# A change to a kernel

A Trainium2 kernel in raw Bass. Each change is traced through the code before it is run; then its result is given, and at the end why.

## The inputs

From the reference program:

~~~python
kernel_name = 'mk_xattn_ffn_d1_seqx_r4_f09b31'
~~~

The reference program's inputs, by name, type and shape:

~~~text
x: float32 [32, 128, 1024]
ctx_4096: float32 [32, 128, 1024]
L0_ffn_A: float32 [64, 16, 1024]
L0_ffn_B: float32 [64, 1024, 16]
L0_ffn_Wr: float32 [64, 1024]
~~~

## The kernel

This version passes the check below. Parts that the changes do not touch are left out, as marked.

~~~python
import concourse.bass as bass
from concourse import mybir
from contextlib import ExitStack
import numpy as np
L = 128
D = 1024
ROWS = 32
CH = 512
NT = CH // L
HALF = L // 2
TOPK = int(2 * np.log(L))
assert TOPK == 9
EXPERTS, RANK, CHOSEN = 64, 16, 16
KR_ALL = EXPERTS * RANK
SCALING = 32.0 / RANK
NC = D // L
AWC = KR_ALL + EXPERTS
GROUPS = ((0, 512), (512, 800), (800, AWC))
LN_EPS = 1e-5
TAKEN = -3.0e38
PLAIN = ("ident", "corr_inv")
SPLIT = ("even_fwd", "even_fwd_v", "odd_fwd", "odd_fwd_v", "even_inv", "odd_inv")
# ... lines 23 to 43 left out
    return dict(ident=np.eye(L), corr_inv=inv, even_fwd=even, even_fwd_v=even_v, odd_fwd=odd,
                odd_fwd_v=odd_v, even_inv=even_inv, odd_inv=odd_inv)
# ... lines 46 to 53 left out
        hi = high_part(m[n])
        parts += [hi, high_part(m[n] - hi)]
    sign = np.where(np.arange(L) < HALF, 1.0, -1.0).astype(np.float32)[:, None]
    return plain, np.concatenate(parts, 1).astype(np.float32), sign
def build(nc: bass.Bass, x, ctx, a_t, wr_t, b_t, plain_c, split_c, sign_c, out):
    fp32 = mybir.dt.float32
    fp32r = mybir.dt.float32r
    ALU = mybir.AluOpType
    ACT = mybir.ActivationFunctionType
    stack = ExitStack()
    with stack:
        def sb(name, shape, dt=fp32):
            return stack.enter_context(nc.sbuf_tensor(name, shape, dt))
        def sem(name):
            return stack.enter_context(nc.semaphore(name))
        aw = [sb(f"aw_{p}", [L, NC, AWC], fp32r) for p in ("hi", "lo")]
        bt = [sb(f"bt_{p}", [L, NC, D], fp32r) for p in ("hi", "lo")]
        plain = sb("plain", [L, len(PLAIN), L])
        split = sb("split", [L, 2 * len(SPLIT), L], fp32r)
        sign = sb("sign", [L, 1])
        ident = plain[:, 0, :]
        corr_inv = plain[:, 1, :]
        def const(name):
            n = 2 * SPLIT.index(name)
            return split[:, n, :], split[:, n + 1, :]
        xa = sb("xa", [L, 2, D])
        c32 = sb("c32", [L, 2, CH])
        c_op = [sb(f"c_{p}", [L, CH], fp32r) for p in ("hi", "lo")]
        q_op = [sb(f"q_{p}", [L, CH], fp32r) for p in ("hi", "lo")]
        qf = sb("qf", [L, CH])
        qs = sb("qs", [L, CH])
        ke_r = sb("ke_r", [L, 2, CH])
        ke_i = sb("ke_i", [L, 2, CH])
        ko_r = sb("ko_r", [L, CH])
# ... lines 88 to 90 left out
        wt_op = [sb(f"wt_{p}", [L, CH], fp32r) for p in ("hi", "lo")]
        ze_op = wt_op
        zo_op = [sb(f"zo_{p}", [L, CH], fp32r) for p in ("hi", "lo")]
        we = sb("we", [L, CH])
        we_s = sb("we_s", [L, CH])
        wo = sb("wo", [L, CH])
        wo_s = sb("wo_s", [L, CH])
        res = sb("res", [L, 2, D])
        act_in = sb("act_in", [L, D])
        t_op = [sb(f"t_{p}", [L, NC, L], fp32r) for p in ("hi", "lo")]
# ... lines 101 to 120 left out
        out_scale = sb("out_scale", [L, 1])
        bank = [stack.enter_context(nc.psum_tensor(f"bank{b}", [L, 512], fp32)) for b in range(8)]
        P_H = bank[0:3]
        P_Y = bank[0:2]
        P_T = bank[3:5]
        P_KO, P_OUT = bank[3], bank[4]
        P_WT = P_WE = bank[5]
        P_Q = P_WO = bank[6]
        P_KE = P_CORR = bank[7]
        stage = [res[:, 0, :], res[:, 1, :], act_in[:, :]]
        jobs = [(split_c[:, 0:D], D, split[:, :, :].rearrange("p n l -> p (n l)")[:, 0:D], None),
                (split_c[:, D:], 2 * len(SPLIT) * L - D,
                 split[:, :, :].rearrange("p n l -> p (n l)")[:, D:], None)]
        jobs += [(a_t[c * L:(c + 1) * L, :], KR_ALL, aw[0][:, c, 0:KR_ALL], aw[1][:, c, 0:KR_ALL])
                 for c in range(NC)]
        jobs += [(wr_t.rearrange("(c p) e -> p c e", p=L), NC * EXPERTS, aw[0][:, :, KR_ALL:], aw[1][:, :, KR_ALL:])]
        jobs += [(b_t[c * L:(c + 1) * L, :], D, bt[0][:, c, :], bt[1][:, c, :]) for c in range(NC)]
        def staged(n):
            v = stage[n % 3][:, 0:jobs[n][1]]
            return v.rearrange("p (c e) -> p c e", e=EXPERTS) if jobs[n][1] == NC * EXPERTS and jobs[n][3] is not None else v
        const_in = sem("const_in")
        staged_in = [sem(f"staged_in{n}") for n in range(3)]
        x_in = [sem(f"x_in{p}") for p in range(2)]
        c_in = [sem(f"c_in{p}") for p in range(2)]
        q_swapped, ke_doubled, ko_doubled = sem("q_swapped"), sem("ke_doubled"), sem("ko_doubled")
        we_swapped, wo_swapped = sem("we_swapped"), sem("wo_swapped")
        stored = [sem(f"stored{p}") for p in range(2)]
        zeroed = sem("zeroed")
        q_lo, c_lo, q_terms, e_terms, o_terms = (sem(n) for n in ("q_lo", "c_lo", "q_terms", "e_terms", "o_terms"))
        ze_lo, zo_lo, w_ready, half_kept = (sem(n) for n in ("ze_lo", "zo_lo", "w_ready", "half_kept"))
        ln1, ln2, rstd1, rstd2 = (sem(n) for n in ("ln1", "ln2", "rstd1", "rstd2"))
        hi_staged = sem("hi_staged")
        q_hi, q_full, c_hi, wt_hi, q_out, ke_out, ko_out = (
            sem(n) for n in ("q_hi", "q_full", "c_hi", "wt_hi", "q_out", "ke_out", "ko_out"))
        t_hi, we_out, wo_out, ze_hi, zo_hi, w_exp, ln_out, gate_exp = (
            sem(n) for n in ("t_hi", "we_out", "wo_out", "ze_hi", "zo_hi", "w_exp", "ln_out", "gate_exp"))
        lo_staged = sem("lo_staged")
        mv1, mv2, wt_lo, t_lo, zc, ze, zo, marked8, w_summed, x2 = (
            sem(n) for n in ("mv1", "mv2", "wt_lo", "t_lo", "zc", "ze", "zo", "marked8", "w_summed", "x2"))
        gates_marked, gated, result = (sem(n) for n in ("gates_marked", "gated", "result"))
        ln1_step, ln2_step, top_step, gate_step = (sem(n) for n in ("ln1_step", "ln2_step", "top_step", "gate_step"))
        wt_mm, q_mm, ke_mm, t_mm, we_mm, wo_mm, corr_mm, ko_mm, out_mm, h_mm, y_mm = (
            sem(n) for n in ("wt_mm", "q_mm", "ke_mm", "t_mm", "we_mm", "wo_mm", "corr_mm", "ko_mm", "out_mm",
                             "h_mm", "y_mm"))
        def after(eng, s, n):
            if not (isinstance(n, int) and n <= 0):
                eng.wait_ge(s, n)
# ... lines 168 to 176 left out
        def iterations(eng, body):
            def peeled(i):
                body(i // 2, i % 2, i < ROWS, 1 <= i <= ROWS, i >= 2, i + 1 < ROWS)
            for i in (0, 1):
                peeled(i)
            with eng.Fori(1, ROWS // 2 - 1) as m:
                body(m, 0, True, True, True, True)
                body(m, 1, True, True, True, True)
            for i in range(ROWS - 2, ROWS + 2):
                peeled(i)
        block = stack.enter_context(nc.Block())
        @block.sync
        def _(sp):
            sp.dma_start(plain[:, :, :], plain_c.rearrange("p (n l) -> p n l", l=L)).then_inc(const_in, 16)
            sp.dma_start(sign[:, :], sign_c).then_inc(const_in, 16)
            def stage_in(n):
                if n >= 3:
                    sp.wait_ge(hi_staged, n - 2)
                    after(sp, lo_staged, n - 4)
                sp.dma_start(staged(n), jobs[n][0]).then_inc(staged_in[n % 3], 16)
            def load_x(row, k):
                sp.dma_start(xa[:, k, :], x[bass.ds(row, 1), :, :].rearrange("a p d -> (a p) d")).then_inc(x_in[k], 16)
            def load_c(row, s):
                sp.dma_start(c32[:, s, :], ctx[bass.ds(row, 1), :, s * CH:(s + 1) * CH]
                             .rearrange("a p d -> (a p) d")).then_inc(c_in[s], 16)
            load_x(0, 0)
            load_c(0, 0)
            stage_in(0)
            stage_in(1)
            load_c(0, 1)
            for n in range(2, len(jobs)):
                stage_in(n)
            def body(m, k, att, back, ffn, more):
                i = 2 * m + k
                if isinstance(m, int):
# ... lines 212 to 214 left out
                for s in range(2):
                    u = 2 * i + s
                    v = u - 1
                    if att:
                        sp.wait_ge(q_out, u + 1)
                        after(sp, zc, u)
                        sp.dma_start(qs[1:HALF, :], qf[HALF + 1:L, :]).then_inc(q_swapped, 16)
                        sp.dma_start(qs[HALF + 1:L, :], qf[1:HALF, :]).then_inc(q_swapped, 16)
                        sp.wait_ge(ke_out, u + 1)
                        sp.dma_start(ke_r[HALF + 1:L, s, :], ke_r[1:HALF, s, :]).then_inc(ke_doubled, 16)
# ... lines 225 to 238 left out
                    if att:
                        sp.wait_ge(ko_out, u + 1)
                        sp.dma_start(ko_r[HALF:L, :], ko_r[0:HALF, :]).then_inc(ko_doubled, 16)
                        sp.dma_start(ko_i[0:HALF, :], ko_i[HALF:L, :]).then_inc(ko_doubled, 16)
                    if s == 0 and more:
                        after(sp, x2, 2 * i)
                        after(sp, half_kept, i)
                        load_x(next_row, 1 - k)
                    if s == 1 and ffn:
                        sp.wait_ge(result, 2 * (i - 1))
                        sp.dma_start(out[bass.ds(done_row, 1), :, :].rearrange("a p d -> (a p) d"),
                                     res[:, k, :]).then_inc(stored[k], 16)
            iterations(sp, body)
            for k in range(2):
                sp.wait_ge(stored[k], 16 * (ROWS // 2))
        @block.tensor
        def _(pe):
            def three(dst, st, mv_, start, stop):
                nc.tensor.matmul(dst, st[0], mv_[0], start=start, stop=False)
                nc.tensor.matmul(dst, st[0], mv_[1], start=False, stop=False)
                return nc.tensor.matmul(dst, st[1], mv_[0], start=False, stop=stop)
            def pair(t):
                return t[0][:, :], t[1][:, :]
            def transposes(lo):
                for h in range(2):
                    for c in range(NC // 2):
                        last = nc.tensor.transpose(P_T[h][:, c * L:(c + 1) * L],
                                                   act_in[:, (4 * h + c) * L:(4 * h + c + 1) * L], ident)
                    last.then_inc(t_mm, 1)
            def h_group(g, j):
                lo, hi = GROUPS[g]
                for c in range(NC):
                    if g == 2 and c % 4 == 0:
                        pe.wait_ge(t_hi, 4 * j + c // 4 + 1)
                        pe.wait_ge(t_lo, 4 * j + c // 4 + 1)
                    last = three(P_H[g][:, 0:hi - lo], (t_op[0][:, c, :], t_op[1][:, c, :]),
                                 (aw[0][:, c, lo:hi], aw[1][:, c, lo:hi]), c == 0, c == NC - 1)
                last.then_inc(h_mm, 1)
            def y_half(h, j):
                for c in range(NC):
                    if h == 0 and c % 4 == 0:
                        pe.wait_ge(t_hi, 4 * j + c // 4 + 3)
                        pe.wait_ge(t_lo, 4 * j + c // 4 + 3)
                    last = three(P_Y[h][:, :], (t_op[0][:, c, :], t_op[1][:, c, :]),
                                 (bt[0][:, c, h * 512:(h + 1) * 512], bt[1][:, c, h * 512:(h + 1) * 512]),
                                 c == 0, c == NC - 1)
                last.then_inc(y_mm, 1)
            pe.wait_ge(const_in, 32)
            pe.wait_ge(hi_staged, len(jobs))
            pe.wait_ge(lo_staged, len(jobs) - 2)
            def body(m, k, att, back, ffn, more):
                i = 2 * m + k
                j = i - 2
                for s in range(2):
                    u = 2 * i + s
                    v = u - 1
                    prev = back if s == 0 else att
                    if prev:
                        pe.wait_ge(w_ready, v + 1)
                        after(pe, we_out, v)
                        for t in range(NT):
                            last = nc.tensor.transpose(P_WT[:, t * L:(t + 1) * L], w[:, t, :], ident)
                        last.then_inc(wt_mm, 1)
                    if att:
                        pe.wait_ge(q_hi, u + 1)
                        pe.wait_ge(q_lo, u + 1)
                        after(pe, wo_out, u - 1)
                        three(P_Q[:, :], const("even_fwd"), pair(q_op), True, True).then_inc(q_mm, 1)
                        pe.wait_ge(c_hi, u + 1)
                        pe.wait_ge(c_lo, u + 1)
                        three(P_KE[:, :], const("even_fwd_v"), pair(c_op), True, True).then_inc(ke_mm, 1)
                    if ffn:
                        if s == 0:
                            pe.wait_ge(ln_out, j + 1)
                        else:
                            pe.wait_ge(gated, 3 * (j + 1))
                        after(pe, ko_out, u if att else 2 * ROWS)
                        after(pe, x2, v if prev else 2 * ROWS)
                        transposes(s)
                    if prev:
                        pe.wait_ge(wt_hi, v + 1)
                        pe.wait_ge(wt_lo, v + 1)
                        three(P_WE[:, :], const("even_fwd"), pair(wt_op), True, True).then_inc(we_mm, 1)
                        if att:
                            pe.wait_ge(q_out, u + 1)
                        three(P_WO[:, :], const("odd_fwd"), pair(wt_op), True, True).then_inc(wo_mm, 1)
                    if ffn and s == 0:
                        after(pe, result, 2 * j)
                        h_group(2, j)
# ... lines 328 to 330 left out
                    if att:
# ... lines 332 to 337 left out
                        if not ffn:
                            after(pe, ko_out, u)
                        three(P_KO[:, :], const("odd_fwd_v"), pair(c_op), True, True).then_inc(ko_mm, 1)
                    if prev:
                        pe.wait_ge(ze_hi, v + 1)
                        pe.wait_ge(ze_lo, v + 1)
                        pe.wait_ge(zo_hi, v + 1)
                        pe.wait_ge(zo_lo, v + 1)
                        if not ffn:
                            after(pe, x2, v)
                        three(P_OUT[:, :], const("even_inv"), pair(ze_op), True, False)
                        three(P_OUT[:, :], const("odd_inv"), pair(zo_op), False, True).then_inc(out_mm, 1)
                    if ffn and s == 0:
                        h_group(0, j)
                    if ffn and s == 1:
                        y_half(1, j)
            iterations(pe, body)
        @block.scalar
        def _(act):
            def copy(dst, src):
                return nc.scalar.activation(dst, src, ACT.Copy)
            def norm(dst, src, n):
                return nc.scalar.activation(dst, src, ACT.Identity, bias=shift[:, n:n + 1], scale=rstd[:, n:n + 1])
            def split_c_hi(u, s, i):
                act.wait_ge(c_in[s], 16 * (i + 1))
                after(act, ko_mm, u)
                copy(c_op[0][:, :], c32[:, s, :]).then_inc(c_hi, 1)
            def split_q_hi(u, s, i, k):
                act.wait_ge(ln1, i + 1)
                after(act, corr_mm, u)
                xs = xa[:, k, s * CH:(s + 1) * CH]
                norm(qf[:, :], xs, 0).then_inc(q_full, 1)
                norm(q_op[0][:, :], xs, 0).then_inc(q_hi, 1)
            for n, (_, _, hi, lo) in enumerate(jobs):
                act.wait_ge(staged_in[n % 3], 16 * (n // 3 + 1))
                copy(hi, staged(n)).then_inc(hi_staged, 1)
            split_c_hi(0, 0, 0)
            split_q_hi(0, 0, 0, 0)
            def body(m, k, att, back, ffn, more):
                i = 2 * m + k
                j = i - 2
                for s in range(2):
                    u = 2 * i + s
                    v = u - 1
                    prev = back if s == 0 else att
                    if prev:
                        act.wait_ge(wt_mm, v + 1)
                        after(act, out_mm, v)
                        copy(wt_op[0][:, :], P_WT[:, :]).then_inc(wt_hi, 1)
                    if att:
                        act.wait_ge(q_mm, u + 1)
                        copy(qf[:, :], P_Q[:, :]).then_inc(q_out, 1)
                        act.wait_ge(ke_mm, u + 1)
                        after(act, e_terms, u - 1)
                        copy(ke_r[:, s, :], P_KE[:, :])
                        copy(ke_i[HALF:L, s, :], P_KE[HALF:L, :]).then_inc(ke_out, 1)
                    if ffn:
                        for h in range(2):
                            act.wait_ge(t_mm, 4 * j + 2 * s + h + 1)
                            if h == 0:
                                if s == 0:
                                    after(act, y_mm, 2 * j)
                                else:
                                    act.wait_ge(h_mm, 3 * (j + 1))
                            copy(t_op[0][:, 4 * h:4 * h + 4, :].rearrange("p c l -> p (c l)"), P_T[h][:, :])\
                                .then_inc(t_hi, 1)
                    if prev:
                        act.wait_ge(we_mm, v + 1)
                        after(act, ze_lo, v)
                        copy(we[:, :], P_WE[:, :]).then_inc(we_out, 1)
                        act.wait_ge(wo_mm, v + 1)
                        after(act, zo_lo, v)
                        copy(wo[:, :], P_WO[:, :]).then_inc(wo_out, 1)
                        act.wait_ge(ze, v + 1)
                        copy(ze_op[0][:, :], we[:, :]).then_inc(ze_hi, 1)
                        act.wait_ge(zo, v + 1)
                        copy(zo_op[0][:, :], wo[:, :]).then_inc(zo_hi, 1)
                    if ffn and s == 0:
                        act.wait_ge(gates_marked, j + 1)
                        nc.scalar.activation(g_exp[:, :], P_H[2][:, GROUPS[2][1] - GROUPS[2][0] - EXPERTS:
                                                                 GROUPS[2][1] - GROUPS[2][0]],
                                             ACT.Exp, bias=g_neg[:, :]).then_inc(gate_exp, 1)
                    if att:
                        act.wait_ge(marked8, u + 1)
                        for t in range(NT):
                            last = nc.scalar.activation(w[:, t, :], P_CORR[:, t * L:(t + 1) * L], ACT.Exp,
                                                        bias=neg_max[:, t:t + 1])
                        last.then_inc(w_exp, 1)
                        act.wait_ge(ko_mm, u + 1)
                        after(act, o_terms, u)
                        copy(ko_r[:, :], P_KO[:, :])
                        copy(ko_i[HALF:L, :], P_KO[HALF:L, :]).then_inc(ko_out, 1)
                    if att and (s == 0 or more):
                        split_c_hi(u + 1, 1 - s, i + s)
                        split_q_hi(u + 1, 1 - s, i + s, k if s == 0 else 1 - k)
                    if s == 1 and back:
                        act.wait_ge(ln2, i)
                        after(act, t_mm, 4 * (j + 1))
                        norm(act_in[:, :], res[:, 1 - k, :], 1).then_inc(ln_out, 1)
            iterations(act, body)
        @block.gpsimd
        def _(pool):
# ... lines 440 to 450 left out
            def scale_and_shift(n, row, ready, rooted, done):
                alone(pool, ready, row + 1)
                nc.gpsimd.tensor_scalar(rstd[:, n:n + 1], mv[:, n, 1:2], LN_EPS, 1.0, ALU.add, ALU.mult)\
                    .then_inc(rooted, 1)
                pool.wait_ge(rooted, 2 * row + 1)
                tt(rstd[:, n:n + 1], rstd[:, n:n + 1], minus_half[:, :], ALU.pow).then_inc(rooted, 1)
                alone(pool, rooted, 2 * row + 2)
                nc.gpsimd.tensor_scalar(shift[:, n:n + 1], mv[:, n, 0:1], -1.0, rstd[:, n:n + 1],
                                        ALU.mult, ALU.mult).then_inc(done, 1)
# ... lines 460 to 462 left out
            def body(m, k, att, back, ffn, more):
                i = 2 * m + k
                j = i - 2
                for s in range(2):
                    u = 2 * i + s
                    v = u - 1
                    prev = back if s == 0 else att
                    if att:
                        pool.wait_ge(q_swapped, 32 * (u + 1))
                        pool.wait_ge(ke_doubled, 32 * (u + 1))
                        tt(qf[:, :], qf[:, :], ke_r[:, s, :], ALU.mult)
                        tt(qs[:, :], qs[:, :], ke_i[:, s, :], ALU.mult).then_inc(q_terms, 1)
                    if prev:
                        pool.wait_ge(we_swapped, 32 * (v + 1))
                        tt(we[:, :], we[:, :], ke_r[:, 1 - s, :], ALU.mult)
                        tt(we_s[:, :], we_s[:, :], ke_i[:, 1 - s, :], ALU.mult).then_inc(e_terms, 1)
                        pool.wait_ge(wo_swapped, 32 * (v + 1))
                        pool.wait_ge(ko_doubled, 32 * (v + 1))
                        tt(wo[:, :], wo[:, :], ko_r[:, :], ALU.mult)
                        tt(wo_s[:, :], wo_s[:, :], ko_i[:, :], ALU.mult).then_inc(o_terms, 1)
                        pool.wait_ge(ze_hi, v + 1)
                        tt(ze_op[1][:, :], we[:, :], ze_op[0][:, :].bitcast(fp32), ALU.subtract).then_inc(ze_lo, 1)
                        pool.wait_ge(zo_hi, v + 1)
                        tt(zo_op[1][:, :], wo[:, :], zo_op[0][:, :].bitcast(fp32), ALU.subtract).then_inc(zo_lo, 1)
                    if s == 1 and more:
                        pool.wait_ge(q_hi, 2 * i + 2)
                        scale_and_shift(0, i + 1, mv1, rstd1, ln1)
                    if s == 0 and back:
                        pool.wait_ge(x2, 2 * i - 1)
                        if back and ffn:
                            alone(pool, stored[1 - k], 16 * (m + k - 1))
                        nc.gpsimd.tensor_copy(res[:, 1 - k, 0:CH], xa[:, 1 - k, 0:CH]).then_inc(half_kept, 1)
                    if att and (s == 0 or more):
                        split_c_lo(u + 1, 1 - s)
                        split_q_lo(u + 1)
                    if att:
                        pool.wait_ge(w_summed, u + 1)
                        tt(w[:, :, :], w[:, :, :], w_inv[:, :, None].broadcast_to([L, NT, L]), ALU.mult)\
                            .then_inc(w_ready, 1)
                    if s == 0 and back:
                        after(pool, ln_out, i - 1)
                        scale_and_shift(1, i - 1, mv2, rstd2, ln2)
            iterations(pool, body)
        @block.vector
        def _(dve):
            tt = nc.vector.tensor_tensor
            stt = nc.vector.scalar_tensor_tensor
            def statistics(src, n, row, step, done):
                for h in range(2):
                    last = nc.vector.bn_stats(stats[:, n, h, :], src[:, h * 512:(h + 1) * 512])
                last.then_inc(step, 1)
                alone(dve, step, row + 1)
                nc.vector.bn_aggr(mv[:, n, :], stats[:, n, :, :]).then_inc(done, 1)
# ... lines 516 to 543 left out
            def gate_h(g, j):
                lo, hi = GROUPS[g][0] // RANK, min(GROUPS[g][1], KR_ALL) // RANK
                dve.wait_ge(h_mm, 3 * j + 3 - g)
                tt(act_in[:, lo * RANK:hi * RANK].rearrange("p (e r) -> p e r", r=RANK),
                   P_H[g][:, 0:(hi - lo) * RANK].rearrange("p (e r) -> p e r", r=RANK),
                   gate[:, lo:hi].unsqueeze(2).broadcast_to([L, hi - lo, RANK]), ALU.mult).then_inc(gated, 1)
            def gates(j):
# ... lines 551 to 563 left out
                stt(gate[:, :], g_mark[:, :], TAKEN, g_exp[:, :], ALU.is_equal, ALU.mult, accum_out=g_sum[:, :])\
                    .then_inc(gate_step, 1)
                dve.wait_ge(gate_step, 6 * j + 4)
                nc.vector.reciprocal(g_inv[:, :], g_sum[:, :]).then_inc(gate_step, 1)
                dve.wait_ge(gate_step, 6 * j + 5)
                nc.vector.tensor_scalar(out_scale[:, :], g_inv[:, :], SCALING, None, ALU.mult).then_inc(gate_step, 1)
            for n, (_, _, hi, lo) in enumerate(jobs):
                if lo is not None:
                    dve.wait_ge(hi_staged, n + 1)
                    tt(lo, staged(n), hi.bitcast(fp32), ALU.subtract).then_inc(lo_staged, 1)
            dve.wait_ge(const_in, 32)
            dve.wait_ge(zeroed, 1)
            dve.wait_ge(x_in[0], 16)
            statistics(xa[:, 0, :], 0, 0, ln1_step, mv1)
            def body(m, k, att, back, ffn, more):
                i = 2 * m + k
                j = i - 2
                for s in range(2):
                    u = 2 * i + s
                    v = u - 1
                    prev = back if s == 0 else att
                    if ffn and s == 1:
                        gate_h(0, j)
                    if prev:
                        dve.wait_ge(wt_hi, v + 1)
                        tt(wt_op[1][:, :], P_WT[:, :], wt_op[0][:, :].bitcast(fp32), ALU.subtract).then_inc(wt_lo, 1)
                    if ffn:
                        for h in range(2):
                            dve.wait_ge(t_hi, 4 * j + 2 * s + h + 1)
                            half = slice(4 * h, 4 * h + 4)
                            tt(t_op[1][:, half, :].rearrange("p c l -> p (c l)"), P_T[h][:, :],
                               t_op[0][:, half, :].rearrange("p c l -> p (c l)").bitcast(fp32), ALU.subtract)\
                                .then_inc(t_lo, 1)
                    if s == 1 and more:
                        dve.wait_ge(x_in[1 - k], 16 * (m + k + 1))
                        dve.wait_ge(ln1, i + 1)
                        statistics(xa[:, 1 - k, :], 0, i + 1, ln1_step, mv1)
                    if att:
                        dve.wait_ge(q_terms, u + 1)
                        stt(qf[:, :], qs[:, :], sign[:, :], qf[:, :], ALU.mult, ALU.add).then_inc(zc, 1)
                    if prev:
                        dve.wait_ge(e_terms, v + 1)
                        stt(we[:, :], we_s[:, :], sign[:, :], we[:, :], ALU.mult, ALU.add).then_inc(ze, 1)
                        dve.wait_ge(o_terms, v + 1)
                        stt(wo[:, :], wo_s[:, :], sign[:, :], wo[:, :], ALU.mult, ALU.add).then_inc(zo, 1)
                    if ffn and s == 0:
                        gates(j)
                        gate_h(2, j)
                    if att:
                        choose_delays(u, P_CORR)
                    if ffn and s == 0:
                        gate_h(1, j)
                    if prev:
                        dve.wait_ge(out_mm, v + 1)
                        if s == 1:
                            half = xa[:, k, 0:CH]
                            tt(half, half, P_OUT[:, :], ALU.add).then_inc(x2, 1)
                        else:
                            after(dve, stored[1 - k], 16 * (m + k - 1))
                            tt(res[:, 1 - k, CH:], xa[:, 1 - k, CH:], P_OUT[:, :], ALU.add).then_inc(x2, 1)
                    if s == 0 and back:
                        dve.wait_ge(x2, 2 * i)
                        dve.wait_ge(half_kept, i)
                        after(dve, ln2, i - 1)
                        statistics(res[:, 1 - k, :], 1, i - 1, ln2_step, mv2)
                    if ffn and s == 1:
                        for h in range(2):
                            dve.wait_ge(y_mm, 2 * j + h + 1)
                            if h == 0:
                                dve.wait_ge(gate_step, 6 * j + 6)
                            half = res[:, k, h * 512:(h + 1) * 512]
                            stt(half, P_Y[h][:, :], out_scale[:, :], half, ALU.mult, ALU.add).then_inc(result, 1)
            iterations(dve, body)
def kernel(x, ctx_4096, L0_ffn_A, L0_ffn_B, L0_ffn_Wr):
    import numpy as _np
# ... lines 639 to 643 left out
    plain_c, split_c, sign_c = constant_arrays()
# ... lines 645 to 653 left out
    args = [nc.dram_tensor(n, v.shape, _mybir.dt.from_np(v.dtype), kind="ExternalInput").ap()
            for n, v in arrays.items()]
    args.append(nc.dram_tensor("out", (ROWS, L, D), _mybir.dt.float32, kind="ExternalOutput").ap())
# ... lines 657 to 660 left out
~~~

## The check

Each version is built for the chip and then run in the instruction-level simulator with its race detector on. The run must end, and the outputs must be finite and agree with the reference within bounds. A version can fail by a data race, a semaphore race, a deadlock, NaN or inf, wrong values, a read of memory that it has not written, or a refusal by the build. The simulator fills memory that was never written with NaN and refuses most reads of bytes that still belong to an earlier tile.

## Change 1, to the kernel above

~~~diff
--- before.py
+++ after.py
@@ -123,23 +123,27 @@
         P_H = bank[0:3]
         P_Y = bank[0:2]
         P_T = bank[3:5]
-        P_KO, P_OUT = bank[3], bank[4]
+        P_KO = bank[3]
         P_WT = P_WE = bank[5]
-        P_Q = P_WO = bank[6]
+        P_Q = P_WO = P_OUT = bank[6]
         P_KE = P_CORR = bank[7]
-        stage = [res[:, 0, :], res[:, 1, :], act_in[:, :]]
-        jobs = [(split_c[:, 0:D], D, split[:, :, :].rearrange("p n l -> p (n l)")[:, 0:D], None),
-                (split_c[:, D:], 2 * len(SPLIT) * L - D,
-                 split[:, :, :].rearrange("p n l -> p (n l)")[:, D:], None)]
-        jobs += [(a_t[c * L:(c + 1) * L, :], KR_ALL, aw[0][:, c, 0:KR_ALL], aw[1][:, c, 0:KR_ALL])
-                 for c in range(NC)]
-        jobs += [(wr_t.rearrange("(c p) e -> p c e", p=L), NC * EXPERTS, aw[0][:, :, KR_ALL:], aw[1][:, :, KR_ALL:])]
-        jobs += [(b_t[c * L:(c + 1) * L, :], D, bt[0][:, c, :], bt[1][:, c, :]) for c in range(NC)]
+        stage = [act_in[:, 0:CH], act_in[:, CH:], res[:, 1, 0:CH], res[:, 1, CH:]]
+        split_flat = split[:, :, :].rearrange("p n l -> p (n l)")
+        jobs = [(split_c[:, n:n + CH], split_flat[:, n:n + CH], None) for n in range(0, 2 * len(SPLIT) * L, CH)]
+        CONSTANTS = len(jobs)
+        jobs += [(wr_t.rearrange("(c p) e -> p c e", p=L), aw[0][:, :, KR_ALL:], aw[1][:, :, KR_ALL:])]
+        for src, dst in ((a_t, aw), (b_t, bt)):
+            jobs += [(src[c * L:(c + 1) * L, n:n + CH], dst[0][:, c, n:n + CH], dst[1][:, c, n:n + CH])
+                     for c in range(NC) for n in (0, CH)]
+        PER_SLOT = -(-(len(jobs) - CONSTANTS) // 4)
         def staged(n):
-            v = stage[n % 3][:, 0:jobs[n][1]]
-            return v.rearrange("p (c e) -> p c e", e=EXPERTS) if jobs[n][1] == NC * EXPERTS and jobs[n][3] is not None else v
+            v = stage[n % 4]
+            return v.rearrange("p (c e) -> p c e", e=EXPERTS) if n == CONSTANTS else v
+        def jobs_of(i, s):
+            first = CONSTANTS + (2 * i + s) * PER_SLOT
+            return range(first, min(first + PER_SLOT, len(jobs)))
         const_in = sem("const_in")
-        staged_in = [sem(f"staged_in{n}") for n in range(3)]
+        staged_in = [sem(f"staged_in{n}") for n in range(4)]
         x_in = [sem(f"x_in{p}") for p in range(2)]
         c_in = [sem(f"c_in{p}") for p in range(2)]
         q_swapped, ke_doubled, ko_doubled = sem("q_swapped"), sem("ke_doubled"), sem("ko_doubled")
@@ -157,6 +161,7 @@
         lo_staged = sem("lo_staged")
         mv1, mv2, wt_lo, t_lo, zc, ze, zo, marked8, w_summed, x2 = (
             sem(n) for n in ("mv1", "mv2", "wt_lo", "t_lo", "zc", "ze", "zo", "marked8", "w_summed", "x2"))
+        real_term, real_terms = sem("real_term"), sem("real_terms")
         gates_marked, gated, result = (sem(n) for n in ("gates_marked", "gated", "result"))
         ln1_step, ln2_step, top_step, gate_step = (sem(n) for n in ("ln1_step", "ln2_step", "top_step", "gate_step"))
         wt_mm, q_mm, ke_mm, t_mm, we_mm, wo_mm, corr_mm, ko_mm, out_mm, h_mm, y_mm = (
@@ -190,10 +195,10 @@
             sp.dma_start(plain[:, :, :], plain_c.rearrange("p (n l) -> p n l", l=L)).then_inc(const_in, 16)
             sp.dma_start(sign[:, :], sign_c).then_inc(const_in, 16)
             def stage_in(n):
-                if n >= 3:
-                    sp.wait_ge(hi_staged, n - 2)
-                    after(sp, lo_staged, n - 4)
-                sp.dma_start(staged(n), jobs[n][0]).then_inc(staged_in[n % 3], 16)
+                if n >= 4:
+                    sp.wait_ge(hi_staged, n - 3)
+                    after(sp, lo_staged, n - 3 - CONSTANTS)
+                sp.dma_start(staged(n), jobs[n][0]).then_inc(staged_in[n % 4], 16)
             def load_x(row, k):
                 sp.dma_start(xa[:, k, :], x[bass.ds(row, 1), :, :].rearrange("a p d -> (a p) d")).then_inc(x_in[k], 16)
             def load_c(row, s):
@@ -201,11 +206,9 @@
                              .rearrange("a p d -> (a p) d")).then_inc(c_in[s], 16)
             load_x(0, 0)
             load_c(0, 0)
-            stage_in(0)
-            stage_in(1)
+            for n in range(CONSTANTS):
+                stage_in(n)
             load_c(0, 1)
-            for n in range(2, len(jobs)):
-                stage_in(n)
             def body(m, k, att, back, ffn, more):
                 i = 2 * m + k
                 if isinstance(m, int):
@@ -215,6 +218,10 @@
                 for s in range(2):
                     u = 2 * i + s
                     v = u - 1
+                    if s == 1 and more:
+                        after(sp, x2, 2 * i)
+                        after(sp, half_kept, i)
+                        load_x(next_row, 1 - k)
                     if att:
                         sp.wait_ge(q_out, u + 1)
                         after(sp, zc, u)
@@ -240,10 +247,9 @@
                         sp.wait_ge(ko_out, u + 1)
                         sp.dma_start(ko_r[HALF:L, :], ko_r[0:HALF, :]).then_inc(ko_doubled, 16)
                         sp.dma_start(ko_i[0:HALF, :], ko_i[HALF:L, :]).then_inc(ko_doubled, 16)
-                    if s == 0 and more:
-                        after(sp, x2, 2 * i)
-                        after(sp, half_kept, i)
-                        load_x(next_row, 1 - k)
+                    if isinstance(m, int) and i < 2:
+                        for n in jobs_of(i, s):
+                            stage_in(n)
                     if s == 1 and ffn:
                         sp.wait_ge(result, 2 * (i - 1))
                         sp.dma_start(out[bass.ds(done_row, 1), :, :].rearrange("a p d -> (a p) d"),
@@ -259,7 +265,7 @@
                 return nc.tensor.matmul(dst, st[1], mv_[0], start=False, stop=stop)
             def pair(t):
                 return t[0][:, :], t[1][:, :]
-            def transposes(lo):
+            def transposes():
                 for h in range(2):
                     for c in range(NC // 2):
                         last = nc.tensor.transpose(P_T[h][:, c * L:(c + 1) * L],
@@ -284,43 +290,46 @@
                                  c == 0, c == NC - 1)
                 last.then_inc(y_mm, 1)
             pe.wait_ge(const_in, 32)
-            pe.wait_ge(hi_staged, len(jobs))
-            pe.wait_ge(lo_staged, len(jobs) - 2)
+            pe.wait_ge(hi_staged, CONSTANTS)
             def body(m, k, att, back, ffn, more):
                 i = 2 * m + k
                 j = i - 2
+                if isinstance(m, int) and i == 2:
+                    pe.wait_ge(hi_staged, len(jobs))
+                    pe.wait_ge(lo_staged, len(jobs) - CONSTANTS)
                 for s in range(2):
                     u = 2 * i + s
                     v = u - 1
                     prev = back if s == 0 else att
-                    if prev:
-                        pe.wait_ge(w_ready, v + 1)
-                        after(pe, we_out, v)
-                        for t in range(NT):
-                            last = nc.tensor.transpose(P_WT[:, t * L:(t + 1) * L], w[:, t, :], ident)
-                        last.then_inc(wt_mm, 1)
-                    if att:
-                        pe.wait_ge(q_hi, u + 1)
-                        pe.wait_ge(q_lo, u + 1)
-                        after(pe, wo_out, u - 1)
-                        three(P_Q[:, :], const("even_fwd"), pair(q_op), True, True).then_inc(q_mm, 1)
-                        pe.wait_ge(c_hi, u + 1)
-                        pe.wait_ge(c_lo, u + 1)
-                        three(P_KE[:, :], const("even_fwd_v"), pair(c_op), True, True).then_inc(ke_mm, 1)
                     if ffn:
                         if s == 0:
                             pe.wait_ge(ln_out, j + 1)
                         else:
                             pe.wait_ge(gated, 3 * (j + 1))
                         after(pe, ko_out, u if att else 2 * ROWS)
-                        after(pe, x2, v if prev else 2 * ROWS)
-                        transposes(s)
+                        transposes()
+                    if prev:
+                        pe.wait_ge(w_ready, v + 1)
+                        after(pe, we_out, v)
+                        for t in range(NT):
+                            last = nc.tensor.transpose(P_WT[:, t * L:(t + 1) * L], w[:, t, :], ident)
+                        last.then_inc(wt_mm, 1)
+                    if att:
+                        pe.wait_ge(q_hi, u + 1)
+                        pe.wait_ge(q_lo, u + 1)
+                        after(pe, x2, v)
+                        three(P_Q[:, :], const("even_fwd"), pair(q_op), True, True).then_inc(q_mm, 1)
+                        pe.wait_ge(c_hi, u + 1)
+                        pe.wait_ge(c_lo, u + 1)
+                        three(P_KE[:, :], const("even_fwd_v"), pair(c_op), True, True).then_inc(ke_mm, 1)
                     if prev:
                         pe.wait_ge(wt_hi, v + 1)
                         pe.wait_ge(wt_lo, v + 1)
                         three(P_WE[:, :], const("even_fwd"), pair(wt_op), True, True).then_inc(we_mm, 1)
                         if att:
                             pe.wait_ge(q_out, u + 1)
+                        else:
+                            pe.wait_ge(x2, v)
                         three(P_WO[:, :], const("odd_fwd"), pair(wt_op), True, True).then_inc(wo_mm, 1)
                     if ffn and s == 0:
                         after(pe, result, 2 * j)
@@ -338,19 +347,18 @@
                         if not ffn:
                             after(pe, ko_out, u)
                         three(P_KO[:, :], const("odd_fwd_v"), pair(c_op), True, True).then_inc(ko_mm, 1)
+                    if ffn and s == 0:
+                        h_group(0, j)
+                    if ffn and s == 1:
+                        y_half(1, j)
                     if prev:
                         pe.wait_ge(ze_hi, v + 1)
                         pe.wait_ge(ze_lo, v + 1)
                         pe.wait_ge(zo_hi, v + 1)
                         pe.wait_ge(zo_lo, v + 1)
-                        if not ffn:
-                            after(pe, x2, v)
+                        pe.wait_ge(wo_out, v + 1)
                         three(P_OUT[:, :], const("even_inv"), pair(ze_op), True, False)
                         three(P_OUT[:, :], const("odd_inv"), pair(zo_op), False, True).then_inc(out_mm, 1)
-                    if ffn and s == 0:
-                        h_group(0, j)
-                    if ffn and s == 1:
-                        y_half(1, j)
             iterations(pe, body)
         @block.scalar
         def _(act):
@@ -368,9 +376,11 @@
                 xs = xa[:, k, s * CH:(s + 1) * CH]
                 norm(qf[:, :], xs, 0).then_inc(q_full, 1)
                 norm(q_op[0][:, :], xs, 0).then_inc(q_hi, 1)
-            for n, (_, _, hi, lo) in enumerate(jobs):
-                act.wait_ge(staged_in[n % 3], 16 * (n // 3 + 1))
-                copy(hi, staged(n)).then_inc(hi_staged, 1)
+            def stage_hi(n):
+                act.wait_ge(staged_in[n % 4], 16 * (n // 4 + 1))
+                copy(jobs[n][1], staged(n)).then_inc(hi_staged, 1)
+            for n in range(CONSTANTS):
+                stage_hi(n)
             split_c_hi(0, 0, 0)
             split_q_hi(0, 0, 0, 0)
             def body(m, k, att, back, ffn, more):
@@ -380,17 +390,6 @@
                     u = 2 * i + s
                     v = u - 1
                     prev = back if s == 0 else att
-                    if prev:
-                        act.wait_ge(wt_mm, v + 1)
-                        after(act, out_mm, v)
-                        copy(wt_op[0][:, :], P_WT[:, :]).then_inc(wt_hi, 1)
-                    if att:
-                        act.wait_ge(q_mm, u + 1)
-                        copy(qf[:, :], P_Q[:, :]).then_inc(q_out, 1)
-                        act.wait_ge(ke_mm, u + 1)
-                        after(act, e_terms, u - 1)
-                        copy(ke_r[:, s, :], P_KE[:, :])
-                        copy(ke_i[HALF:L, s, :], P_KE[HALF:L, :]).then_inc(ke_out, 1)
                     if ffn:
                         for h in range(2):
                             act.wait_ge(t_mm, 4 * j + 2 * s + h + 1)
@@ -402,12 +401,28 @@
                             copy(t_op[0][:, 4 * h:4 * h + 4, :].rearrange("p c l -> p (c l)"), P_T[h][:, :])\
                                 .then_inc(t_hi, 1)
                     if prev:
+                        act.wait_ge(wt_mm, v + 1)
+                        after(act, out_mm, v)
+                        copy(wt_op[0][:, :], P_WT[:, :]).then_inc(wt_hi, 1)
+                    if att:
+                        act.wait_ge(q_mm, u + 1)
+                        copy(qf[:, :], P_Q[:, :]).then_inc(q_out, 1)
+                        act.wait_ge(ke_mm, u + 1)
+                        after(act, ze, u - 1)
+                        copy(ke_r[:, s, :], P_KE[:, :])
+                        copy(ke_i[HALF:L, s, :], P_KE[HALF:L, :]).then_inc(ke_out, 1)
+                    if prev:
                         act.wait_ge(we_mm, v + 1)
                         after(act, ze_lo, v)
                         copy(we[:, :], P_WE[:, :]).then_inc(we_out, 1)
                         act.wait_ge(wo_mm, v + 1)
                         after(act, zo_lo, v)
                         copy(wo[:, :], P_WO[:, :]).then_inc(wo_out, 1)
+                    if s == 0 and back:
+                        act.wait_ge(x2, 2 * i - 1)
+                        after(act, stored[1 - k], 16 * (m + k - 1))
+                        copy(res[:, 1 - k, 0:CH], xa[:, 1 - k, 0:CH]).then_inc(half_kept, 1)
+                    if prev:
                         act.wait_ge(ze, v + 1)
                         copy(ze_op[0][:, :], we[:, :]).then_inc(ze_hi, 1)
                         act.wait_ge(zo, v + 1)
@@ -424,12 +439,15 @@
                                                         bias=neg_max[:, t:t + 1])
                         last.then_inc(w_exp, 1)
                         act.wait_ge(ko_mm, u + 1)
-                        after(act, o_terms, u)
+                        after(act, zo, u)
                         copy(ko_r[:, :], P_KO[:, :])
                         copy(ko_i[HALF:L, :], P_KO[HALF:L, :]).then_inc(ko_out, 1)
                     if att and (s == 0 or more):
                         split_c_hi(u + 1, 1 - s, i + s)
                         split_q_hi(u + 1, 1 - s, i + s, k if s == 0 else 1 - k)
+                    if isinstance(m, int) and i < 2:
+                        for n in jobs_of(i, s):
+                            stage_hi(n)
                     if s == 1 and back:
                         act.wait_ge(ln2, i)
                         after(act, t_mm, 4 * (j + 1))
@@ -470,28 +488,23 @@
                     if att:
                         pool.wait_ge(q_swapped, 32 * (u + 1))
                         pool.wait_ge(ke_doubled, 32 * (u + 1))
-                        tt(qf[:, :], qf[:, :], ke_r[:, s, :], ALU.mult)
                         tt(qs[:, :], qs[:, :], ke_i[:, s, :], ALU.mult).then_inc(q_terms, 1)
                     if prev:
                         pool.wait_ge(we_swapped, 32 * (v + 1))
-                        tt(we[:, :], we[:, :], ke_r[:, 1 - s, :], ALU.mult)
                         tt(we_s[:, :], we_s[:, :], ke_i[:, 1 - s, :], ALU.mult).then_inc(e_terms, 1)
                         pool.wait_ge(wo_swapped, 32 * (v + 1))
                         pool.wait_ge(ko_doubled, 32 * (v + 1))
-                        tt(wo[:, :], wo[:, :], ko_r[:, :], ALU.mult)
                         tt(wo_s[:, :], wo_s[:, :], ko_i[:, :], ALU.mult).then_inc(o_terms, 1)
                         pool.wait_ge(ze_hi, v + 1)
                         tt(ze_op[1][:, :], we[:, :], ze_op[0][:, :].bitcast(fp32), ALU.subtract).then_inc(ze_lo, 1)
                         pool.wait_ge(zo_hi, v + 1)
                         tt(zo_op[1][:, :], wo[:, :], zo_op[0][:, :].bitcast(fp32), ALU.subtract).then_inc(zo_lo, 1)
+                    if s == 1 and back:
+                        after(pool, ln_out, i - 1)
+                        scale_and_shift(1, i - 1, mv2, rstd2, ln2)
                     if s == 1 and more:
                         pool.wait_ge(q_hi, 2 * i + 2)
                         scale_and_shift(0, i + 1, mv1, rstd1, ln1)
-                    if s == 0 and back:
-                        pool.wait_ge(x2, 2 * i - 1)
-                        if back and ffn:
-                            alone(pool, stored[1 - k], 16 * (m + k - 1))
-                        nc.gpsimd.tensor_copy(res[:, 1 - k, 0:CH], xa[:, 1 - k, 0:CH]).then_inc(half_kept, 1)
                     if att and (s == 0 or more):
                         split_c_lo(u + 1, 1 - s)
                         split_q_lo(u + 1)
@@ -499,9 +512,6 @@
                         pool.wait_ge(w_summed, u + 1)
                         tt(w[:, :, :], w[:, :, :], w_inv[:, :, None].broadcast_to([L, NT, L]), ALU.mult)\
                             .then_inc(w_ready, 1)
-                    if s == 0 and back:
-                        after(pool, ln_out, i - 1)
-                        scale_and_shift(1, i - 1, mv2, rstd2, ln2)
             iterations(pool, body)
         @block.vector
         def _(dve):
@@ -567,10 +577,10 @@
                 nc.vector.reciprocal(g_inv[:, :], g_sum[:, :]).then_inc(gate_step, 1)
                 dve.wait_ge(gate_step, 6 * j + 5)
                 nc.vector.tensor_scalar(out_scale[:, :], g_inv[:, :], SCALING, None, ALU.mult).then_inc(gate_step, 1)
-            for n, (_, _, hi, lo) in enumerate(jobs):
-                if lo is not None:
-                    dve.wait_ge(hi_staged, n + 1)
-                    tt(lo, staged(n), hi.bitcast(fp32), ALU.subtract).then_inc(lo_staged, 1)
+            def stage_lo(n):
+                _, hi, lo = jobs[n]
+                dve.wait_ge(hi_staged, n + 1)
+                tt(lo, staged(n), hi.bitcast(fp32), ALU.subtract).then_inc(lo_staged, 1)
             dve.wait_ge(const_in, 32)
             dve.wait_ge(zeroed, 1)
             dve.wait_ge(x_in[0], 16)
@@ -582,11 +592,6 @@
                     u = 2 * i + s
                     v = u - 1
                     prev = back if s == 0 else att
-                    if ffn and s == 1:
-                        gate_h(0, j)
-                    if prev:
-                        dve.wait_ge(wt_hi, v + 1)
-                        tt(wt_op[1][:, :], P_WT[:, :], wt_op[0][:, :].bitcast(fp32), ALU.subtract).then_inc(wt_lo, 1)
                     if ffn:
                         for h in range(2):
                             dve.wait_ge(t_hi, 4 * j + 2 * s + h + 1)
@@ -594,25 +599,55 @@
                             tt(t_op[1][:, half, :].rearrange("p c l -> p (c l)"), P_T[h][:, :],
                                t_op[0][:, half, :].rearrange("p c l -> p (c l)").bitcast(fp32), ALU.subtract)\
                                 .then_inc(t_lo, 1)
+                    if prev:
+                        dve.wait_ge(wt_hi, v + 1)
+                        tt(wt_op[1][:, :], P_WT[:, :], wt_op[0][:, :].bitcast(fp32), ALU.subtract).then_inc(wt_lo, 1)
+                    if s == 1 and back:
+                        dve.wait_ge(x2, 2 * i)
+                        dve.wait_ge(half_kept, i)
+                        after(dve, ln2, i - 1)
+                        statistics(res[:, 1 - k, :], 1, i - 1, ln2_step, mv2)
+                    if att:
+                        dve.wait_ge(q_swapped, 32 * (u + 1))
+                        dve.wait_ge(ke_doubled, 32 * (u + 1))
+                        tt(qf[:, :], qf[:, :], ke_r[:, s, :], ALU.mult).then_inc(real_term, 1)
+                        dve.wait_ge(real_term, u + 1)
+                        dve.wait_ge(q_terms, u + 1)
+                        stt(qf[:, :], qs[:, :], sign[:, :], qf[:, :], ALU.mult, ALU.add).then_inc(zc, 1)
+                    if prev:
+                        dve.wait_ge(we_swapped, 32 * (v + 1))
+                        tt(we[:, :], we[:, :], ke_r[:, 1 - s, :], ALU.mult)
+                        dve.wait_ge(wo_swapped, 32 * (v + 1))
+                        dve.wait_ge(ko_doubled, 32 * (v + 1))
+                        tt(wo[:, :], wo[:, :], ko_r[:, :], ALU.mult).then_inc(real_terms, 1)
+                    if ffn and s == 0:
+                        gates(j)
+                        gate_h(2, j)
                     if s == 1 and more:
                         dve.wait_ge(x_in[1 - k], 16 * (m + k + 1))
                         dve.wait_ge(ln1, i + 1)
                         statistics(xa[:, 1 - k, :], 0, i + 1, ln1_step, mv1)
-                    if att:
-                        dve.wait_ge(q_terms, u + 1)
-                        stt(qf[:, :], qs[:, :], sign[:, :], qf[:, :], ALU.mult, ALU.add).then_inc(zc, 1)
-                    if prev:
+                    if prev:
+                        dve.wait_ge(real_terms, v + 1)
                         dve.wait_ge(e_terms, v + 1)
                         stt(we[:, :], we_s[:, :], sign[:, :], we[:, :], ALU.mult, ALU.add).then_inc(ze, 1)
                         dve.wait_ge(o_terms, v + 1)
                         stt(wo[:, :], wo_s[:, :], sign[:, :], wo[:, :], ALU.mult, ALU.add).then_inc(zo, 1)
-                    if ffn and s == 0:
-                        gates(j)
-                        gate_h(2, j)
                     if att:
                         choose_delays(u, P_CORR)
                     if ffn and s == 0:
                         gate_h(1, j)
+                        gate_h(0, j)
+                    if ffn and s == 1:
+                        for h in range(2):
+                            dve.wait_ge(y_mm, 2 * j + h + 1)
+                            if h == 0:
+                                dve.wait_ge(gate_step, 6 * j + 6)
+                            half = res[:, k, h * 512:(h + 1) * 512]
+                            stt(half, P_Y[h][:, :], out_scale[:, :], half, ALU.mult, ALU.add).then_inc(result, 1)
+                    if isinstance(m, int) and i < 2:
+                        for n in jobs_of(i, s):
+                            stage_lo(n)
                     if prev:
                         dve.wait_ge(out_mm, v + 1)
                         if s == 1:
@@ -621,18 +656,6 @@
                         else:
                             after(dve, stored[1 - k], 16 * (m + k - 1))
                             tt(res[:, 1 - k, CH:], xa[:, 1 - k, CH:], P_OUT[:, :], ALU.add).then_inc(x2, 1)
-                    if s == 0 and back:
-                        dve.wait_ge(x2, 2 * i)
-                        dve.wait_ge(half_kept, i)
-                        after(dve, ln2, i - 1)
-                        statistics(res[:, 1 - k, :], 1, i - 1, ln2_step, mv2)
-                    if ffn and s == 1:
-                        for h in range(2):
-                            dve.wait_ge(y_mm, 2 * j + h + 1)
-                            if h == 0:
-                                dve.wait_ge(gate_step, 6 * j + 6)
-                            half = res[:, k, h * 512:(h + 1) * 512]
-                            stt(half, P_Y[h][:, :], out_scale[:, :], half, ALU.mult, ALU.add).then_inc(result, 1)
             iterations(dve, body)
 def kernel(x, ctx_4096, L0_ffn_A, L0_ffn_B, L0_ffn_Wr):
     import numpy as _np
~~~

### Trace

1. The diff, hunk by hunk.
- Banks: P_OUT moves from bank 4 to bank 6, with P_Q and P_WO. Staging becomes four 512-wide slots, `act_in[:, 0:CH], act_in[:, CH:], res[:, 1, 0:CH], res[:, 1, CH:]`. Jobs are re-cut and `jobs_of(i, s)` is added.
- New semaphores `real_term`, `real_terms` and a fourth `staged_in`.
- SP: `stage_in` thresholds change; only the constants stage up front, the rest in rows 0 and 1; `load_x` moves to the start of s == 1.
- PE: the weights wait moves behind `isinstance(m, int) and i == 2`, which none of the peeled rows meets; FFN transposes go first; P_Q waits `x2`; P_OUT waits `wo_out`.
- ACT: `stage_hi` is spread over slots, FFN evacuation goes first, `half_kept` arrives from Pool, and the ke/ko waits become `ze`/`zo`.
- Pool: real products and the residual copy leave; scale 1 moves to s == 1.
- DVE: real products arrive, `stage_lo` is spread, and `gates`, `statistics`, `gate_h(0)` and `result` move.

2. Job counts. `2 * len(SPLIT) * L` = 12·128 = 1536, so CONSTANTS = 3. Weights are 1 + 16 + 16 = 33, total 36, PER_SLOT = 9. The slots take 3–11, 12–20, 21–29 and 30–35. All 36 are covered.

3. Does `stage_in(n)` overwrite a stage slot early? It waits `hi_staged` n−3, so job n−4 has its hi copy. It waits `lo_staged` n−6; lo counts begin at job 3, so count n−6 covers jobs 3 to n−4. For n = 7 that is hi 4, lo 1, meaning job 3. For n = 35 it is hi 32, lo 29, meaning job 31. Reuse between stage jobs is closed.

4. When does other work first take res[:, 1]? ACT's `copy(res[:, 1 - k, 0:CH], ...)` at i = 1 writes res[:, 0]; at i = 2 it writes res[:, 1] after `act.wait_ge(x2, 2 * i - 1)` = 3. The third x2 increment is DVE's at (1, 1), printed after the `stage_lo` loop there. Reads of jobs 34 and 35 therefore precede it. The DVE write of res[:, 1, CH:] follows on DVE and waits for `out_mm` of later work. That half is safe.

5. When does other work first take act_in? At i = 1, s = 1, `back` holds and ACT issues, after `stage_hi(30)`…`stage_hi(35)`: `act.wait_ge(ln2, i)`, `after(act, t_mm, 4 * (j + 1))`, `norm(act_in[:, :], res[:, 1 - k, :], 1)`. Here j = −1, so the t_mm wait is for 0 and vanishes. The remaining wait is ln2 ≥ 1.

6. Which DVE reads of act_in may be outstanding? Jobs 32 and 33 sit in slots 32 % 4 = 0 and 33 % 4 = 1, the two halves of act_in. `stage_lo(32)` and `stage_lo(33)` read `staged(n)` after `hi_staged` 33 and 34, increasing `lo_staged` to 30 and 31. Does any wait before the norm require those counts?
- `stage_hi(35)` waits for staged_in[3], whose DMA waited for lo 29, so only job 31 is covered. `stage_hi(34)` covers less.
- ln2 = 1 comes from Pool's `scale_and_shift(1, 0, mv2, ...)` at (1, 1), fed by DVE `statistics(res[:, 1 - k, :], 1, ...)`, which is issued before the `stage_lo` loop of that slot.
- PE's wait for `lo_staged` 33 is behind `isinstance(m, int) and i == 2` and does not feed ACT's norm.
ACT's body is printed in full and has no `lo_staged` wait. The removed preamble staged everything before the rows, and PE waited for `lo_staged` before any matmul, which ordered the old norm. So the ACT write of act_in and the DVE reads of jobs 32 and 33 are unordered. The Trainium skill states that engines run in parallel and synchronise only through semaphores.

7. Is the likely timing a rescue? ACT still copies 34 and 35 after 33, so DVE probably finishes first. That is elapsed time and no ordering; a detector going by semaphores still sees the conflict.

8. Bank 6. P_Q waits `x2` ≥ v; at slot u the previous P_OUT belongs to u−2, whose read makes x2 = u−1 = v. P_WO waits `q_out` u+1, or x2 v in the tail. P_OUT waits `wo_out` v+1. Each pair in bank 6 is ordered.

9. In-place products. DVE multiplies qf only after both swaps and ke doublings, and `real_term` u+1 guards the combine. The we and wo products sit behind the swaps, and `real_terms` guards both combines. ACT's ke_r overwrite waits `ze` u−1, which covers v = u−2, the last user of that half; ko_r waits `zo` u, issued by DVE earlier in the slot. Pool's ke_i/ko_i reads precede `e_terms` and `o_terms`, which ze and zo wait for. These close.

10. DVE order at i = 2, s = 0: real products, then `gates(j)`, `gate_h(2, j)`, and only then the combine that increments `ze`. ACT's order: `act.wait_ge(ze, v + 1)`, the zo wait, then `gates_marked` and the Exp that increments `gate_exp`. In `gates`, `stt(gate..., g_exp[:, :], ...)` reads that Exp's output. With u = 4, ACT needs ze ≥ 4, and DVE gives it only after gates. The lines between (551 to 563) are left out, so the `gate_exp` wait is not visible; if it is there, DVE waits for ACT and ACT for DVE, a cycle. Without it the read of g_exp would be unordered. The old order put ze and zo before gates. This is a second fault, at row 2.

11. Earlier progress. PE starts after three constants; row 0's slots issue their DMAs at slot end, with ACT and DVE also reaching their staging loops at slot end. `load_x` at (0, 1) has vanishing waits (x2 0, half_kept 0). x2 = 1 is produced at the end of (0, 1) and met by ACT at (1, 0). Nothing printed stops the run before the norm at (1, 1).

12. Weighing. Two faults stand: the unordered reuse of act_in at row 1, on printed lines, and the gates/ze cycle at row 2, which depends on one unseen wait. The act_in conflict is reached first and holds in semaphore order on every schedule. A data race is the forecast, with the hang as the main alternative should the detector overlook accesses that do not overlap in time.

Verdict before the run: it fails with a data race (chance of passing: 3 in 100).

### Result

The version failed with a data race.

~~~text
RaceCondition: Single-core race (core 0)
WRITE(act_in) without proper synchronization with prior op READ(act_in) which is DVE instruction #159, but this WRITE is only synchronized with DVE instructions through #158.
Prior Instruction I-3337 : DVE TensorTensor wait:S[hi_staged]>=33 out=[dt.float32r@bt_lo_set+6144:[[8192, 128], [1, 512]]] in=[dt.float32@act_in_set:[[1024, 128], [1, 512]], dt.float32@bt_hi_set+6144:[[8192, 128], [1, 512]]] op=AluOpType.subtract  update:S[lo_staged]++1
Current Instruction I-2195 : ACT Activation wait:S[ln2]>=1 out=[dt.float32@act_in_set:[[1024, 128], [1, 1024]]] in=[dt.float32@res_set:[[2048, 128], [1, 1024]], dt.float32@shift_set+1:[[2, 128], [1, 1]], dt.float32@rstd_set+1:[[2, 128], [1, 1]], 0] func=ActivationFunctionType.Identity  update:S[ln_out]++1
~~~

## Trying a fix

Steps 5 and 6 found this: I-2195, ACT's norm into `act_in` after ln2 >= 1, lacks an order after I-3337, DVE #159, `stage_lo(32)`. ACT must wait for `lo_staged` 33. Step 10's likely gates/ze cycle is mended by moving ACT's Exp ahead of its `ze` wait.

~~~diff
--- before.py
+++ after.py
@@ -423,9 +423,4 @@
                         after(act, stored[1 - k], 16 * (m + k - 1))
                         copy(res[:, 1 - k, 0:CH], xa[:, 1 - k, 0:CH]).then_inc(half_kept, 1)
-                    if prev:
-                        act.wait_ge(ze, v + 1)
-                        copy(ze_op[0][:, :], we[:, :]).then_inc(ze_hi, 1)
-                        act.wait_ge(zo, v + 1)
-                        copy(zo_op[0][:, :], wo[:, :]).then_inc(zo_hi, 1)
                     if ffn and s == 0:
                         act.wait_ge(gates_marked, j + 1)
@@ -433,4 +428,9 @@
                                                                  GROUPS[2][1] - GROUPS[2][0]],
                                              ACT.Exp, bias=g_neg[:, :]).then_inc(gate_exp, 1)
+                    if prev:
+                        act.wait_ge(ze, v + 1)
+                        copy(ze_op[0][:, :], we[:, :]).then_inc(ze_hi, 1)
+                        act.wait_ge(zo, v + 1)
+                        copy(zo_op[0][:, :], wo[:, :]).then_inc(zo_hi, 1)
                     if att:
                         act.wait_ge(marked8, u + 1)
@@ -451,4 +451,6 @@
                     if s == 1 and back:
                         act.wait_ge(ln2, i)
+                        if isinstance(m, int) and i == 1:
+                            act.wait_ge(lo_staged, len(jobs) - CONSTANTS)
                         after(act, t_mm, 4 * (j + 1))
                         norm(act_in[:, :], res[:, 1 - k, :], 1).then_inc(ln_out, 1)
~~~

DVE raises `lo_staged` to 36 - 3 = 33 at row 1 without needing that norm, so the wait orders every staging read and adds no cycle. PE reaches `h_group(2, j)` from ACT work issued before the Exp, and DVE reaches `gates` from earlier swaps and products, so the moved Exp can be fed. The left-out SP waits and DVE gate lines are the main risk; a further hidden fault in later rows is possible but less likely than a pass. Chance of passing: 80 in 100.

The patched version passed the check.

The run confirms that the version with both hunks passes; it was not run on a chip. The `lo_staged` wait cures the fault. It asks for 33 where 31 would cover both halves of `act_in`, so the norm at row 1 also waits for jobs 34 and 35 and gives up that overlap. Moving the Exp rests on left-out lines of `gates`, and no run tested that hunk alone, so its need is inferred and no run shows it.

## Why change 1 failed

The rule agrees with the Trainium skill: engines run in parallel and only semaphores order them, so a write must be synchronised with an earlier read of the same bytes. In the passing kernel DVE issued every lo subtraction before its row loop, hence before the statistics behind `ln2`. On a chip a late DVE read would subtract from normalised data and spoil `bt_lo`; how often the timing allows that was not run.

The trace in hindsight. The forecast of a data race was right. Step 6 decided it, naming both jobs in `act_in`; the report stops at the first. Step 10 rested partly on left-out lines of `gates`: a cycle if a `gate_exp` wait is there, otherwise an unordered read of `g_exp`. The failing run stopped earlier, so that fault was not run. The patched version issues the Exp before the `ze` and `zo` waits, which removes the cycle if there was one. Both passing versions need DVE's read of `g_exp` ordered after the Exp, and no printed line of DVE before that read gives this order, so the left-out lines very likely hold the `gate_exp` wait and the cycle was very likely real; no run showed it. Step 7's guess that DVE probably finishes first was not run on a chip either; the report confirms that nothing orders the pair.

To carry over. When staging that finished in a preamble is spread into the main loop, check for each staging buffer that its first ordinary writer is ordered, directly or through a chain of waits, after the last staging reader on each engine that reads it; a wait fed by work issued before that reader does not cover it.
